# A change to a kernel

A Trainium2 kernel in raw Bass. Each change is traced through the code before it is run; then its result is given, and at the end why.

## The inputs

From the reference program:

~~~python
kernel_name = 'mk_vit_tower_cls_d1_tok_img768_r4_d9675c'
~~~

The reference program's inputs, by name, type and shape:

~~~text
x: float32 [128, 3, 64, 64]
cls_tok: float32 [1, 1, 192]
L0_tok_proj_weight: float32 [192, 3, 32, 32]
L0_tok_proj_bias: float32 [192]
L0_tok_pinv: float32 [256, 1024]
L0_attn_w_qkv: float32 [192, 576]
L0_attn_b_qkv: float32 [576]
L0_attn_w_out: float32 [192, 192]
L0_attn_b_out: float32 [192]
L0_ffn_in_weight: float32 [768, 192]
L0_ffn_in_bias: float32 [768]
L0_ffn_out_weight: float32 [768, 192]
~~~

## The kernel

This version passes the check below. Parts that the changes do not touch are left out, as marked.

~~~python
from contextlib import ExitStack
import concourse.bass as bass
from concourse import mybir
F32 = mybir.dt.float32
F32R = mybir.dt.float32r
ALU = mybir.AluOpType
ACT = mybir.ActivationFunctionType
AX = mybir.AxisListType
P = 128
E = 192
EH = E // 2
HEADS, DK = 12, 16
HH = HEADS // 2
B, C, PIX = 128, 3, 256
OLD = 1024
NP, NT = 16, 17
GB = 16
G = B // GB
GT = GB * NP
TILES = GT // P
QT = GB * NT
QW = QT + 32 - NT
SB = 8
STEPS = GB // SB
HK = HH * NT
HID = 768
HC = HID // P
# ... lines 28 to 31 left out
def vit_tower(nc, xt, wt, pinvt, pbias, cls, wqkv, bqkv, wout, bout, win, bin_, w2, ident, hmask, out_p, out_c):
    with ExitStack() as ctx:
# ... lines 34 to 47 left out
        bqkv_s = sb("bqkv_s", [EH, 6])
        wout_s = sb("wout_s", [EH, 2, E])
        bin_s = sb("bin_s", [P, HC])
        w2_s = sb("w2_s", [P, HC, E])
        pbias_s = sb("pbias_s", [P, E])
# ... lines 53 to 55 left out
        mask_s = sb("mask_s", [EH, HH])
        mhalf = sb("mhalf", [P, TILES + 1])
        x_s = sb("x_s", [P, 2, XC, GT])
        h_s = sb("h_s", [P, TILES, E])
        hcls = sb("hcls", [P, E])
        hb_s = sb("hb_s", [P, G, TILES, E])
# ... lines 62 to 66 left out
        xn1 = sb("xn1", [P, TILES, E])
        xn2 = sb("xn2", [P, TILES + 1, E])
        xs1 = sb("xs1", [P, TILES, 2, E], F32R)
        xs2 = sb("xs2", [P, TILES + 1, 2, E], F32R)
        xT1 = sb("xT1", [P, 3, GT], F32R)
        xT2 = sb("xT2", [P, 3, GT + P], F32R)
        qT = sb("qT", [EH, 2, 2, QW])
        kT = sb("kT", [EH, 2, QT])
        vT = sb("vT", [EH, 2, QT])
        kbd = sb("kbd", [EH, 2, 2, GB, HK])
        vm = sb("vm", [EH, 2, 2, GB, HK])
        vbd = sb("vbd", [HK, 2, 2, 4, EH])
# ... lines 79 to 84 left out
        cx = sb("cx", [P, 2, E])
        cT = sb("cT", [EH, 2, 2, GT])
        cTc = sb("cTc", [EH, 2, B])
        h2 = sb("h2", [P, 2, TILES, E])
        h2c = sb("h2c", [P, E])
        win_raw = wt_s[:, 0:4, :].rearrange("p a b -> p (a b)").rearrange("p (c h) -> p c h", c=3)
        gl = wt_s[:, 4:8, :].rearrange("p a b -> p (a b)").rearrange("p (c h) -> p c h", c=HC)
        os_ = sb("os", [P, 2, TILES, E])
        osc = sb("osc", [P, E])
# ... lines 94 to 101 stand in the diff
        out_done = [sem("out_done0"), sem("out_done1"), sem("out_done2")]
        pe_fold, pe_embed, pe_t1, pe_qkv, pe_s, pe_pt, pe_vbd, pe_pv, pe_ct, pe_o, pe_t2, pe_f1, pe_f2 = map(sem, (
            "pe_fold", "pe_embed", "pe_t1", "pe_qkv", "pe_s", "pe_pt", "pe_vbd", "pe_pv", "pe_ct", "pe_o", "pe_t2",
            "pe_f1", "pe_f2"))
        pe_cls_t, pe_cls_qkv = sem("pe_cls_t"), sem("pe_cls_qkv")
        act_x1, act_qkv, act_exp, act_pt, act_vbd, act_ct, act_x2, act_g, act_hi1, act_hi2, act_w = map(sem, (
            "act_x1", "act_qkv", "act_exp", "act_pt", "act_vbd", "act_ct", "act_x2", "act_g", "act_hi1", "act_hi2",
            "act_w"))
        act_cls_x, act_cls_hi, act_cls_qkv = map(sem, ("act_cls_x", "act_cls_hi", "act_cls_qkv"))
        dve_fold, dve_h, dve_xn, dve_lo, dve_k, dve_v, dve_sub, dve_cx, dve_h2, dve_xn2, dve_lo2, dve_out = map(sem, (
            "dve_fold", "dve_h", "dve_xn", "dve_lo", "dve_k", "dve_v", "dve_sub", "dve_cx", "dve_h2", "dve_xn2",
            "dve_lo2", "dve_out"))
        dve_ve, dve_chain, dve_cls_xn, dve_cls_lo, dve_init, dve_w = map(sem, (
            "dve_ve", "dve_chain", "dve_cls_xn", "dve_cls_lo", "dve_init", "dve_w"))
        pool_rstd, pool_hb = sem("pool_rstd"), sem("pool_hb")
        ITER = range(-2, G + 1)
        order = [("cls", 0)]
        for i in ITER:
            if i >= 1:
                order.append(("ln2", i - 1))
            if i + 2 < G:
                order.append(("ln1", i + 2))
        nth = {what: n + 1 for n, what in enumerate(order)}
        block = ctx.enter_context(nc.Block())
        @block.sync
        def _(sp):
            def load_x(g):
                if g >= 2:
                    sp.wait_ge(pe_embed, TILES * (g - 1))
                sp.dma_start(x_s[:, g % 2], xt[g]).then_inc(x_in[g % 2], 16)
            for k in range(OC):
                sp.dma_start(wt_s[:, k], wt[:, k]).then_inc(w_in[k], 16)
                if k % 2 == 0:
# ... lines 135 to 145 stand in the diff
                if g + 5 < G:
                    load_x(g + 5)
                sp.wait_ge(dve_out, TILES * (g + 1))
                sp.dma_start(out_p[g], os_[:, g % 2]).then_inc(out_done[g % 2], 16)
            sp.wait_ge(dve_out, TILES * G + 1)
            sp.dma_start(out_c, osc[:]).then_inc(out_done[2], 16)
            sp.wait_ge(out_done[0], 16 * (G // 2))
            sp.wait_ge(out_done[1], 16 * (G // 2))
            sp.wait_ge(out_done[2], 16)
        @block.tensor
        def _(pe):
            def mm(out, lhsT, rhs, start, stop):
                return pe.matmul(out, lhsT, rhs, start=start, stop=stop)
            def split_product(out, hi, lo, cols, xT, n):
                mm(out, hi[:, 0, cols], xT[:, 0, 0:n], True, False)
                mm(out, lo[:, 0, cols], xT[:, 0, 0:n], False, False)
                mm(out, lo[0:E - P, 1, cols], xT[0:E - P, 1, 0:n], False, False)
                mm(out, hi[:, 1, cols], xT[:, 1, 0:n], False, False)
                return mm(out, hi[:, 2, cols], xT[:, 2, 0:n], False, True)
            def fold(k):
                pe.wait_ge(w_in[k], 32 if k % 2 == 0 else 16)
                for ph in range(2):
                    for n in range(2):
                        last = mm(fold_ps[2 * ph + n][:, 0:288], pinv_s[:, k, ph * P:(ph + 1) * P],
                                  wt_s[:, k, n * 288:(n + 1) * 288], k == 0, k == OC - 1)
                        if k == OC - 1:
                            last.then_inc(pe_fold, 1)
            def embed(g, t, bank):
                if t == 0:
                    pe.wait_ge(x_in[g % 2], 16 * (g // 2 + 1))
                for c in range(XC):
                    last = mm(bank[:, 0:E], x_s[:, g % 2, c, t * P:(t + 1) * P], wf[:, c % 2, c // 2, :],
                              c == 0, c == XC - 1)
                last.then_inc(pe_embed, 1)
            def turn(bank, xs, t):
                src = xs[:, t].rearrange("p a e -> p (a e)")
                for c in range(3):
                    last = pe.transpose(bank[:, c * P:(c + 1) * P].bitcast(F32R), src[:, c * P:(c + 1) * P], id_r[:, :])
                return last
            def project(bank, f, n, at=0):
                for m in range(2):
                    last = split_product(bank[0:EH, at + m * n:at + (m + 1) * n], wqkv_hi, wqkv_lo,
                                         slice(f * E + m * EH, f * E + (m + 1) * EH), xT1, n)
                return last
            def scores(s):
                g = s // STEPS
                pe.wait_ge(dve_k, g + 1)
                if s >= 1:
                    pe.wait_ge(dve_sub, s)
                for tl in range(2):
                    for j in range(4):
                        b = (s % STEPS) * SB + tl * 4 + j
                        for hf in range(2):
                            last = mm(s_ps[32 * j:32 * j + 32, tl * 204 + hf * HK:tl * 204 + (hf + 1) * HK],
                                      qT[:, g % 2, hf, b * NT:b * NT + 32], kbd[:, g % 2, hf, b, :], True, True)
                last.then_inc(pe_s, 1)
            def v_blocks(s, q):
                g, n = s // STEPS, 4 * s + q
                tl, hf = q // 2, q % 2
                if q == 0:
                    pe.wait_ge(dve_v, g + 1)
                if n >= 2:
                    pe.wait_ge(act_vbd, n - 1)
                for j in range(4):
                    b = (s % STEPS) * SB + tl * 4 + j
                    last = pe.transpose(v_ps[q % 2][0:HK, j * EH:(j + 1) * EH], vm[:, g % 2, hf, b, :],
                                        id_s[0:EH, 0:EH])
                last.then_inc(pe_vbd, 1)
            def p_transposes(s):
                pe.wait_ge(act_exp, s + 1)
                if s >= 1:
                    pe.wait_ge(act_ct, s)
                for tl in range(2):
                    for hf in range(2):
                        last = pe.transpose(a_ps[0:HK, (tl * 2 + hf) * P:(tl * 2 + hf + 1) * P],
                                            pexp[:, tl, hf * HK:(hf + 1) * HK], id_s[:, :])
                last.then_inc(pe_pt, 1)
            def pv(s):
                pe.wait_ge(act_pt, s + 1)
                pe.wait_ge(act_vbd, 4 * s + 4)
                for tl in range(2):
                    for hf in range(2):
                        for j in range(4):
                            last = mm(a_ps[32 * j:32 * j + 32, tl * E + hf * EH:tl * E + (hf + 1) * EH],
                                      pT[:, tl, hf, 32 * j:32 * j + 32], vbd[:, tl, hf, j, :], True, True)
                last.then_inc(pe_pv, 1)
            def c_transposes(s):
                pe.wait_ge(dve_cx, s + 1)
                for tl in range(2):
                    for hf in range(2):
                        last = pe.transpose(a_ps[0:EH, (hf * 2 + tl) * P:(hf * 2 + tl + 1) * P],
                                            cx[:, tl, hf * EH:(hf + 1) * EH], id_s[:, :])
                last.then_inc(pe_ct, 1)
            def out_proj(bank, lhs, t):
                for kc in range(2):
                    last = mm(bank[:, 0:E], lhs[:, kc, t * P:(t + 1) * P], wout_s[:, kc, :], kc == 0, kc == 1)
                last.then_inc(pe_o, 1)
            def ffn1(bank, f):
                for m in range(2):
                    last = split_product(bank[:, m * GT:(m + 1) * GT], win_hi, win_lo,
                                         slice((2 * f + m) * P, (2 * f + m + 1) * P), xT2, GT)
                last.then_inc(pe_f1, 1)
            def ffn2(bank, t):
                for c in range(HC):
                    last = mm(bank[:, 0:E], gl[:, c, t * P:(t + 1) * P], w2_s[:, c, :], c == 0, c == HC - 1)
                last.then_inc(pe_f2, 1)
            for k in range(4):
                fold(k)
            pe.wait_ge(dve_cls_lo, 1)
            turn(d_ps[0], xs1, 0).then_inc(pe_cls_t, 1)
            fold(4)
            fold(5)
            pe.wait_ge(act_cls_x, 1)
            pe.wait_ge(dve_w, 1)
            for f in range(3):
                last = project(d_ps[1], f, GB, at=f * 2 * GB)
            last.then_inc(pe_cls_qkv, 1)
# ... lines 263 to 330 stand in the diff
                        pe.wait_ge(dve_h, TILES * a + 2)
                    turn(d_ps[1], xs2, 0)
                    if prj:
                        pe.wait_ge(act_qkv, 3 * p + 1)
# ... lines 335 to 344 stand in the diff
                        pe.wait_ge(dve_w, 2)
# ... lines 346 to 389 stand in the diff
        @block.scalar
        def _(act):
            act.dma_start(hcls[:], cls.partition_broadcast(P)).then_inc(cls_in, 16)
            act.dma_start(wqkv_raw[:], wqkv).then_inc(wqkv_in, 16)
            for dst, src in ((id_s[:], ident), (mask_s[:], hmask), (bqkv_s[:], bqkv),
                             (pbias_s[:], pbias.partition_broadcast(P)), (bout_s[:], bout.partition_broadcast(P))):
                act.dma_start(dst, src).then_inc(small_in, 16)
            def exp(s):
                act.wait_ge(dve_sub, s + 1)
                if s >= 1:
                    act.wait_ge(pe_pt, s)
                act.activation(pexp[:], ssub[:], ACT.Exp, scale=SCALE).then_inc(act_exp, 1)
            def p_out(s):
                act.wait_ge(pe_pt, s + 1)
                act.activation(pT[:].rearrange("p a b q -> p (a b q)"), a_ps[0:HK, :], ACT.Copy).then_inc(act_pt, 1)
            def v_out(s, q):
                n = 4 * s + q
                act.wait_ge(pe_vbd, n + 1)
                if q == 0 and s >= 1:
                    act.wait_ge(pe_pv, s)
                act.activation(vbd[:, q // 2, q % 2].rearrange("p j e -> p (j e)"),
                               v_ps[q % 2][0:HK, 0:4 * EH], ACT.Copy).then_inc(act_vbd, 1)
            def c_out(s):
                g = s // STEPS
                act.wait_ge(pe_ct, s + 1)
                if s % STEPS == 0 and g >= 2:
                    act.wait_ge(pe_o, TILES * (g - 1))
                src = a_ps[0:EH, :].rearrange("p (h b q) -> p h b q", h=2, q=32)
                dst = cT[:, g % 2, :, (s % STEPS) * P:(s % STEPS + 1) * P].rearrange("p h (b q) -> p h b q", q=NP)
                act.activation(dst, src[:, :, :, 0:NP], ACT.Copy)
                act.activation(cTc[:, :, s * SB:(s + 1) * SB], src[:, :, :, NP], ACT.Copy).then_inc(act_ct, 1)
            def with_bias(f, m, src, dst):
                return act.activation(dst, src, ACT.Identity, bias=bqkv_s[:, 2 * f + m:2 * f + m + 1])
            def images(f, r, m):
                return (qT[:, r, m, 0:QT], kT[:, m, :], vT[:, m, :])[f].rearrange("p (b t) -> p b t", t=NT)
            def qkv_out(g, f):
                act.wait_ge(pe_qkv, 3 * g + f + 1)
                if f == 0 and g >= 2:
                    act.wait_ge(pe_s, STEPS * (g - 1))
# ... lines 429 to 435 stand in the diff
                return act.activation(xT[:, :, t * P:(t + 1) * P],
                                      bank[:, 0:3 * P].rearrange("p (c t) -> p c t", c=3), ACT.Copy)
            def high(xs, xn, n):
                return act.activation(xs[:, 0:n, 0, :], xn[:, 0:n, :], ACT.Copy)
            def gelu(g, f):
                act.wait_ge(pe_f1, 3 * g + f + 1)
                if f == 0 and g >= 1:
                    act.wait_ge(pe_f2, TILES * g)
                for m in range(2):
                    last = act.activation(gl[:, 2 * f + m, 0:GT], d_ps[(3, 0, 1)[f]][:, m * GT:(m + 1) * GT],
                                          ACT.Gelu, bias=bin_s[:, 2 * f + m:2 * f + m + 1])
                last.then_inc(act_g, 1)
# ... lines 448 to 450 left out
            high(xs1, xn1, 1).then_inc(act_cls_hi, 1)
            act.wait_ge(wqkv_in, 16)
            act.activation(wqkv_hi[:], wqkv_raw[:], ACT.Copy).then_inc(act_w, 1)
            act.wait_ge(pe_cls_t, 1)
            turn_out(d_ps[0], xT1, 0).then_inc(act_cls_x, 1)
            act.wait_ge(dve_init, 1)
            act.wait_ge(pe_cls_qkv, 1)
            for f in range(3):
                for m in range(2):
                    for r in range(2 if f == 0 else 1):
# ... lines 461 to 504 stand in the diff
                    act.activation(win_hi[:], win_raw, ACT.Copy).then_inc(act_w, 1)
                if fin:
                    act.wait_ge(pe_t2, d + 1)
                    if d >= 1:
# ... lines 509 to 536 stand in the diff
            for c in range(HC):
                act.wait_ge(pe_f1, 3 * (G - 1) + c + 1)
                act.activation(gl[:, c, :], tail_ps[c][:, 0:GT + P], ACT.Gelu,
                               bias=bin_s[:, c:c + 1]).then_inc(act_g, 1)
        @block.vector
        def _(dve):
            linked = [0]
            def link(ins):
# ... lines 545 to 547 left out
            def stats(src, ln, n):
                for t in range(n):
                    link(dve.bn_stats(st[:, ln, t, :], src(t)))
                for t in range(n):
                    ins = dve.bn_aggr(mv[:, ln, t, :], st[:, ln, t, :])
                link(ins)
                dve.tensor_scalar(ve[:, ln, 0:n], mv[:, ln, 0:n, 1], EPS, None, ALU.add).then_inc(dve_ve, 1)
            def normalise(src, dst, ln, n, what):
                dve.wait_ge(pool_rstd, nth[what])
                for t in range(n):
                    ins = dve.tensor_scalar(dst[:, t, :], src(t), mv[:, ln, t, 0:1], rstd[:, ln, t:t + 1],
                                            ALU.subtract, ALU.mult)
                return ins
            def low(xs, xn, n):
                return dve.tensor_tensor(xs[:, 0:n, 1, :], xn[:, 0:n, :], xs[:, 0:n, 0, :].bitcast(F32), ALU.subtract)
            def softmax_top(s):
                dve.wait_ge(pe_s, s + 1)
                sc = s_ps[:, 0:2 * HEADS * NT].rearrange("p (h k) -> p h k", k=NT)
                link(dve.tensor_reduce(smax[:], sc, AX.X, ALU.max))
                if s >= 1:
                    dve.wait_ge(act_exp, s)
                dve.tensor_tensor(ssub[:].rearrange("p a (h k) -> p (a h) k", k=NT), sc,
                                  smax[:].unsqueeze(2).to_broadcast([P, 2 * HEADS, NT]),
                                  ALU.subtract).then_inc(dve_sub, 1)
            def softmax_sum(s):
                dve.wait_ge(act_exp, s + 1)
                link(dve.tensor_reduce(ssum[:], pexp[:].rearrange("p a (h k) -> p (a h) k", k=NT), AX.X, ALU.add))
                dve.reciprocal(rinv[:], ssum[:]).then_inc(dve_chain, 1)
                linked[0] += 1
                return linked[0]
            def context(s, summed):
                dve.wait_ge(pe_pv, s + 1)
                dve.wait_ge(dve_chain, summed)
                if s >= 1:
                    dve.wait_ge(pe_ct, s)
                dve.tensor_tensor(cx[:].rearrange("p a (h d) -> p (a h) d", d=DK),
                                  a_ps[:, 0:2 * E].rearrange("p (h d) -> p h d", d=DK),
                                  rinv[:].unsqueeze(2).to_broadcast([P, 2 * HEADS, DK]),
                                  ALU.mult).then_inc(dve_cx, 1)
            def masks(g, src, dst, f, done):
                dve.wait_ge(act_qkv, 3 * g + f + 1)
                if g >= 2:
                    if f == 1:
                        dve.wait_ge(pe_s, STEPS * (g - 1))
                    else:
                        dve.wait_ge(pe_vbd, 4 * STEPS * (g - 1))
                for h in range(HH):
                    ins = dve.tensor_scalar(
                        dst[:, g % 2, :, :, h * NT:(h + 1) * NT].rearrange("p a b t -> p (a b) t"),
                        src[:].rearrange("p a (b t) -> p (a b) t", t=NT), mask_s[:, h:h + 1], None, ALU.mult)
# ... lines 598 to 604 left out
            stats(lambda t: hcls[:], 0, 1)
            normalise(lambda t: hcls[:], xn1, 0, 1, ("cls", 0)).then_inc(dve_cls_xn, 1)
            dve.wait_ge(act_cls_hi, 1)
            low(xs1, xn1, 1).then_inc(dve_cls_lo, 1)
            dve.wait_ge(act_w, 1)
            dve.tensor_tensor(wqkv_lo[:], wqkv_raw[:, 0:2], wqkv_hi[:, 0:2].bitcast(F32),
                              ALU.subtract).then_inc(dve_w, 1)
            for n in range(4):
                dve.wait_ge(pe_fold, n + 1)
# ... lines 614 to 627 stand in the diff
                        dve.wait_ge(pe_o, TILES * d + t + 1)
                        dve.tensor_tensor(h2[:, d % 2, t, :], d_ps[t][:, 0:E], hb_s[:, d, t, :],
# ... lines 630 to 696 stand in the diff
            normalise(lambda t: last_h2[t], xn2, 1, TILES + 1, ("ln2", d)).then_inc(dve_xn2, 1)
# ... lines 698 to 708 stand in the diff
                pool.wait_ge(dve_ve, nth[what])
                pool.tensor_tensor(rstd[:, ln, 0:n], ve[:, ln, 0:n], mhalf[:, 0:n], ALU.pow).then_inc(pool_rstd, 1)
            pool.wait_ge(dve_init, 1)
            inverse_root(0, 1, ("cls", 0))
            pool.wait_ge(small_in, 16 * 5)
            pool.wait_ge(cls_in, 16)
            pool.tensor_tensor(hbcls[:], hcls[:], bout_s[:], ALU.add)
            for i in ITER:
                a, d = i + 2, i - 1
                if d >= 0:
                    inverse_root(1, TILES + (d == G - 1), ("ln2", d))
                if a < G:
                    inverse_root(0, TILES, ("ln1", a))
                    pool.tensor_tensor(hb_s[:, a], h_s[:], bout_s[:].unsqueeze(1).to_broadcast([P, TILES, E]),
                                       ALU.add).then_inc(pool_hb, 1)
def kernel(x, cls_tok, L0_tok_proj_weight, L0_tok_proj_bias, L0_tok_pinv, L0_attn_w_qkv, L0_attn_b_qkv,
# ... lines 725 to 732 left out
    xp = np.asarray(x).reshape(G, GB, C, 4, 16, 4, 16).transpose(0, 2, 4, 6, 1, 3, 5)
    xp = xp.reshape(G, XC, P, GT).transpose(0, 2, 1, 3)
    wt = np.asarray(L0_tok_proj_weight).reshape(E, C, OC, P).transpose(3, 2, 1, 0).reshape(P, OC, C * E)
    pinvt = np.asarray(L0_tok_pinv).reshape(PIX, OC, P).transpose(2, 1, 0)
    arrays = {
# ... lines 738 to 740 left out
        "bqkv": lay(np.asarray(L0_attn_b_qkv).reshape(6, EH).T),
        "wout": lay(np.asarray(L0_attn_w_out).reshape(2, EH, E).transpose(1, 0, 2)),
# ... lines 743 to 751 left out
    out_p = nc.dram_tensor("out_p", [G, P, TILES, E], F32, kind="ExternalOutput").ap()
# ... lines 753 to 755 left out
    patches = np.asarray(r["out_p"]).transpose(0, 2, 1, 3).reshape(B, NP, E)
    return np.concatenate([np.asarray(r["out_c"]).reshape(B, 1, E), patches], axis=1)
~~~

## The check

Each version is built for the chip and then run in the instruction-level simulator with its race detector on. The run must end, and the outputs must be finite and agree with the reference within bounds. A version can fail by a data race, a semaphore race, a deadlock, NaN or inf, wrong values, a read of memory that it has not written, or a refusal by the build. The simulator fills memory that was never written with NaN and refuses most reads of bytes that still belong to an earlier tile.

## Change 1, to the kernel above

~~~diff
--- before.py
+++ after.py
@@ -94,8 +94,13 @@
         d_ps = [pb("d0"), pb("d1"), pb("d2"), pb("d3")]
         s_ps, a_ps = pb("s_ps"), pb("a_ps")
         v_ps = [pb("v0"), pb("v1")]
-        tail_ps = [d_ps[1], d_ps[2], s_ps, a_ps, d_ps[0], d_ps[3]]
+        tail_ps = [d_ps[0], d_ps[1], s_ps, a_ps, d_ps[2], d_ps[3]]
+        last_ps = [v_ps[0], v_ps[1], d_ps[0]]
         fold_ps = [s_ps, a_ps, v_ps[0], v_ps[1]]
+        def qkv_bank(p, f):
+            return d_ps[(2, 3, 0 if p else 1)[f]]
+        def turn_bank(p, t):
+            return d_ps[t + (2 if p else 0)]
         w_in = [sem(f"w_in{k}") for k in range(OC)]
         x_in = [sem("x_in0"), sem("x_in1")]
         cls_in, small_in, wqkv_in, late_in, win_in = map(sem, ("cls_in", "small_in", "wqkv_in", "late_in", "win_in"))
@@ -135,11 +140,11 @@
                     sp.dma_start(pinv_s[:, k:k + 2], pinvt[:, k:k + 2]).then_inc(w_in[k], 16)
             load_x(0)
             load_x(1)
+            load_x(2)
             sp.wait_ge(pe_fold, 4)
             sp.dma_start(win_raw, win).then_inc(win_in, 16)
             for dst, src in ((wout_s[:], wout), (bin_s[:], bin_), (w2_s[:], w2)):
                 sp.dma_start(dst, src).then_inc(late_in, 16)
-            load_x(2)
             load_x(3)
             load_x(4)
             for g in range(G):
@@ -263,68 +268,89 @@
             fold(6)
             fold(7)
             pe.wait_ge(dve_fold, 4)
-            for i in ITER:
-                att, prj, emb, fin = 0 <= i < G, 0 <= i + 1 < G, i + 2 < G, i >= 1
+            def project_group(p, f):
+                pe.wait_ge(act_x1, p + 1)
+                if f < 2 and p == 0:
+                    pe.wait_ge(dve_h, 2 * TILES)
+                project(qkv_bank(p, f), f, GT).then_inc(pe_qkv, 1)
+            def embed_group(a, t):
+                if t == 0 and a >= 3:
+                    pe.wait_ge(dve_h2, TILES * (a - 2))
+                if a == 0:
+                    pe.wait_ge(act_cls_qkv, 1)
+                if a == 2 and t == 1:
+                    pe.wait_ge(act_qkv, 3)
+                embed(a, t, d_ps[t + (2 if a == 1 else 0)])
+            def turn_group(p):
+                pe.wait_ge(dve_lo, p + 1)
+                if p == 0:
+                    pe.wait_ge(dve_h, TILES)
+                if p >= 3:
+                    pe.wait_ge(dve_out, TILES * (p - 2))
+                turn(turn_bank(p, 0), xs1, 0)
+                turn(turn_bank(p, 1), xs1, 1).then_inc(pe_t1, 1)
+            def second_ffn(e, t):
+                if t == 0:
+                    pe.wait_ge(act_g, 3 * e + 3)
+                ffn2(d_ps[2 + t], t)
+            for a in range(2):
+                for t in range(TILES):
+                    embed_group(a, t)
+            turn_group(0)
+            for f in range(3):
+                project_group(0, f)
+            for i in range(G):
+                prj, emb, fin = i + 1 < G, i + 2 < G, i >= 1
                 p, a, d = i + 1, i + 2, i - 1
                 s0, s1 = STEPS * i, STEPS * i + 1
-                if i == G:
-                    break
-                if fin:
+                if i == 0:
+                    embed_group(a, 0)
+                    embed_group(a, 1)
+                scores(s0)
+                if i >= 1:
+                    c_transposes(s0 - 1)
+                if i >= 2:
+                    second_ffn(i - 2, 0)
+                if i == 0:
+                    turn_group(p)
+                v_blocks(s0, 0)
+                v_blocks(s0, 1)
+                if i >= 2:
+                    second_ffn(i - 2, 1)
+                if i == 0:
+                    project_group(p, 0)
+                if fin:
+                    if d == 0:
+                        pe.wait_ge(late_in, 16 * 3)
                     pe.wait_ge(act_ct, STEPS * (d + 1))
-                if att:
-                    scores(s0)
-                if fin:
-                    if d >= 1:
-                        pe.wait_ge(act_g, 3 * d)
-                    else:
-                        pe.wait_ge(late_in, 16 * 3)
                     out_proj(d_ps[0], cT[:, d % 2], 0)
                     out_proj(d_ps[1], cT[:, d % 2], 1)
-                if att:
-                    v_blocks(s0, 0)
-                    v_blocks(s0, 1)
-                if prj and i >= 0:
-                    pe.wait_ge(dve_lo, p + 1)
-                    if d >= 1:
-                        pe.wait_ge(dve_out, TILES * d)
-                    turn(d_ps[2], xs1, 0)
-                    turn(d_ps[3], xs1, 1).then_inc(pe_t1, 1)
-                if att:
-                    v_blocks(s0, 2)
-                    v_blocks(s0, 3)
-                if emb:
-                    if fin:
-                        pe.wait_ge(dve_h2, TILES * d + 2)
-                    if i == -2:
-                        pe.wait_ge(act_cls_qkv, 1)
-                    if i == 0:
-                        pe.wait_ge(act_qkv, 3)
-                    embed(a, 0, d_ps[0] if i != -1 else d_ps[2])
-                if att:
-                    p_transposes(s0)
-                if emb:
-                    embed(a, 1, d_ps[1] if i != -1 else d_ps[3])
-                if prj and i < 0:
-                    pe.wait_ge(dve_lo, p + 1)
-                    pe.wait_ge(dve_h, TILES)
-                    turn(d_ps[0], xs1, 0)
-                    turn(d_ps[1], xs1, 1).then_inc(pe_t1, 1)
-                if att:
-                    pv(s0)
-                if prj:
-                    pe.wait_ge(act_x1, p + 1)
-                    if i < 0:
-                        pe.wait_ge(dve_h, 2 * TILES)
-                    project(d_ps[2], 0, GT).then_inc(pe_qkv, 1)
-                    project(d_ps[3], 1, GT).then_inc(pe_qkv, 1)
-                if att:
-                    c_transposes(s0)
-                if prj:
+                v_blocks(s0, 2)
+                v_blocks(s0, 3)
+                if prj and i >= 1:
+                    turn_group(p)
+                p_transposes(s0)
+                if i == 0:
+                    project_group(p, 1)
+                if emb and i >= 1:
+                    embed_group(a, 0)
+                pv(s0)
+                if i == 0:
+                    pe.wait_ge(dve_h, TILES * a + 1)
+                    project_group(p, 2)
+                if emb and i >= 1:
+                    embed_group(a, 1)
+                if prj and i >= 1:
+                    project_group(p, 0)
+                    project_group(p, 1)
+                c_transposes(s0)
+                if prj and i >= 1:
                     if emb:
                         pe.wait_ge(dve_h, TILES * a + 1)
-                    elif fin:
+                    else:
                         pe.wait_ge(dve_h2, TILES * d + 1)
-                    project(d_ps[0], 2, GT).then_inc(pe_qkv, 1)
+                    project_group(p, 2)
+                scores(s1)
                 if fin:
                     pe.wait_ge(dve_lo2, d + 1)
                     if emb:
@@ -335,10 +361,8 @@
                     else:
                         pe.wait_ge(dve_out, TILES * d)
                     turn(d_ps[2], xs2, 1).then_inc(pe_t2, 1)
-                if att:
-                    scores(s1)
-                    v_blocks(s1, 0)
-                    v_blocks(s1, 1)
+                v_blocks(s1, 0)
+                v_blocks(s1, 1)
                 if fin:
                     pe.wait_ge(act_x2, d + 1)
                     if d == 0:
@@ -346,44 +370,38 @@
                     if prj:
                         pe.wait_ge(act_qkv, 3 * p + 2)
                     ffn1(d_ps[3], 0)
-                if att:
-                    v_blocks(s1, 2)
-                    v_blocks(s1, 3)
+                v_blocks(s1, 2)
+                v_blocks(s1, 3)
                 if fin:
                     if prj:
                         pe.wait_ge(act_qkv, 3 * p + 3)
                     ffn1(d_ps[0], 1)
-                if att:
-                    p_transposes(s1)
+                p_transposes(s1)
                 if fin:
                     ffn1(d_ps[1], 2)
-                if att:
-                    pv(s1)
-                if fin:
-                    pe.wait_ge(act_g, 3 * d + 3)
-                    ffn2(d_ps[2], 0)
-                if att:
-                    c_transposes(s1)
-                if fin:
-                    ffn2(d_ps[3], 1)
+                pv(s1)
+            c_transposes(STEPS * G - 1)
             pe.wait_ge(act_g, 3 * (G - 1))
+            second_ffn(G - 2, 0)
             pe.wait_ge(act_ct, STEPS * G)
             out_proj(d_ps[0], cT[:, (G - 1) % 2], 0)
             out_proj(d_ps[1], cT[:, (G - 1) % 2], 1)
-            pe.wait_ge(dve_out, TILES * (G - 1))
-            out_proj(d_ps[2], cTc, 0)
+            out_proj(s_ps, cTc, 0)
+            second_ffn(G - 2, 1)
             pe.wait_ge(dve_lo2, G)
-            turn(d_ps[3], xs2, 0)
-            turn(v_ps[0], xs2, 1)
-            turn(v_ps[1], xs2, 2).then_inc(pe_t2, 1)
+            turn(v_ps[0], xs2, 0)
+            turn(v_ps[1], xs2, 1)
+            turn(a_ps, xs2, 2).then_inc(pe_t2, 1)
             pe.wait_ge(act_x2, G)
             for c in range(HC):
+                if c == 4:
+                    pe.wait_ge(dve_out, TILES * (G - 1))
                 split_product(tail_ps[c][:, 0:GT + P], win_hi, win_lo, slice(c * P, (c + 1) * P), xT2,
                               GT + P).then_inc(pe_f1, 1)
             for c in range(HC):
                 pe.wait_ge(act_g, 3 * (G - 1) + c + 1)
                 for t in range(TILES + 1):
-                    last = mm((v_ps[0], v_ps[1], d_ps[1])[t][:, 0:E], gl[:, c, t * P:(t + 1) * P], w2_s[:, c, :],
+                    last = mm(last_ps[t][:, 0:E], gl[:, c, t * P:(t + 1) * P], w2_s[:, c, :],
                               c == 0, c == HC - 1)
                     if c == HC - 1:
                         last.then_inc(pe_f2, 1)
@@ -429,7 +447,7 @@
                 if f > 0 and g >= 1:
                     act.wait_ge((dve_k, dve_v)[f - 1], g)
                 for m in range(2):
-                    src = d_ps[(2, 3, 0)[f]][0:EH, m * GT:(m + 1) * GT].rearrange("p (b t) -> p b t", t=NP)
+                    src = qkv_bank(g, f)[0:EH, m * GT:(m + 1) * GT].rearrange("p (b t) -> p b t", t=NP)
                     last = with_bias(f, m, src, images(f, g % 2, m)[:, :, 0:NP])
                 last.then_inc(act_qkv, 1)
             def turn_out(bank, xT, t):
@@ -461,44 +479,62 @@
                         last = with_bias(f, m, d_ps[1][0:EH, (2 * f + m) * GB:(2 * f + m + 1) * GB],
                                          images(f, r, m)[:, :, NP])
             last.then_inc(act_cls_qkv, 1)
-            for i in ITER:
-                att, prj, emb, fin = 0 <= i < G, 0 <= i + 1 < G, i + 2 < G, i >= 1
+            def turned_1(p):
+                act.wait_ge(pe_t1, p + 1)
+                if p >= 1:
+                    act.wait_ge(pe_qkv, 3 * p)
+                for t in range(TILES):
+                    last = turn_out(turn_bank(p, t), xT1, t)
+                last.then_inc(act_x1, 1)
+            def high_1(a):
+                act.wait_ge(dve_xn, a + 1)
+                if a >= 1:
+                    act.wait_ge(pe_t1, a)
+                high(xs1, xn1, TILES).then_inc(act_hi1, 1)
+            high_1(0)
+            turned_1(0)
+            qkv_out(0, 0)
+            qkv_out(0, 1)
+            high_1(1)
+            qkv_out(0, 2)
+            for i in range(G):
+                prj, emb, fin = i + 1 < G, i + 2 < G, i >= 1
                 p, a, d = i + 1, i + 2, i - 1
                 s0, s1 = STEPS * i, STEPS * i + 1
-                if i == G:
-                    break
-                if att:
+                if i >= 1:
+                    c_out(s0 - 1)
+                if i == 0:
+                    turned_1(p)
+                    exp(s0)
+                    v_out(s0, 0)
+                    v_out(s0, 1)
+                else:
                     v_out(s0, 0)
                     v_out(s0, 1)
                     exp(s0)
-                if prj:
-                    act.wait_ge(pe_t1, p + 1)
-                    if p >= 1:
-                        act.wait_ge(pe_qkv, 3 * p)
-                    for t in range(TILES):
-                        last = turn_out(d_ps[t + (2 if i >= 0 else 0)], xT1, t)
-                    last.then_inc(act_x1, 1)
-                if att:
-                    v_out(s0, 2)
-                    v_out(s0, 3)
+                v_out(s0, 2)
+                v_out(s0, 3)
+                if prj and i >= 1:
+                    turned_1(p)
+                if i == 0:
+                    qkv_out(p, 0)
+                p_out(s0)
+                if i == 0:
+                    high_1(a)
+                    qkv_out(p, 1)
+                    qkv_out(p, 2)
                 if fin:
                     act.wait_ge(dve_xn2, d + 1)
                     if d >= 1:
                         act.wait_ge(pe_t2, d)
                     high(xs2, xn2, TILES).then_inc(act_hi2, 1)
-                if att:
-                    p_out(s0)
-                if prj:
+                if prj and i >= 1:
                     qkv_out(p, 0)
                     qkv_out(p, 1)
-                if att:
-                    c_out(s0)
-                if emb:
-                    act.wait_ge(dve_xn, a + 1)
-                    if a >= 1:
-                        act.wait_ge(pe_t1, a)
-                    high(xs1, xn1, TILES).then_inc(act_hi1, 1)
-                if prj:
+                c_out(s0)
+                if emb and i >= 1:
+                    high_1(a)
+                if prj and i >= 1:
                     qkv_out(p, 2)
                 if i == 0:
                     act.wait_ge(win_in, 16)
@@ -509,28 +545,23 @@
                         act.wait_ge(pe_f1, 3 * d)
                     turn_out(d_ps[1], xT2, 0)
                     turn_out(d_ps[2], xT2, 1).then_inc(act_x2, 1)
-                if att:
-                    v_out(s1, 0)
-                    v_out(s1, 1)
-                    exp(s1)
-                    v_out(s1, 2)
-                    v_out(s1, 3)
+                v_out(s1, 0)
+                v_out(s1, 1)
+                exp(s1)
+                v_out(s1, 2)
+                v_out(s1, 3)
+                p_out(s1)
                 if fin:
                     if d == 0:
                         act.wait_ge(late_in, 16 * 3)
-                    gelu(d, 0)
-                    gelu(d, 1)
-                if att:
-                    p_out(s1)
-                if fin:
-                    gelu(d, 2)
-                if att:
-                    c_out(s1)
+                    for f in range(3):
+                        gelu(d, f)
+            c_out(STEPS * G - 1)
             act.wait_ge(dve_xn2, G)
             act.wait_ge(pe_t2, G - 1)
             high(xs2, xn2, TILES + 1).then_inc(act_hi2, 1)
             act.wait_ge(pe_t2, G)
-            for t, bank in enumerate((d_ps[3], v_ps[0], v_ps[1])):
+            for t, bank in enumerate((v_ps[0], v_ps[1], a_ps)):
                 last = turn_out(bank, xT2, t)
             last.then_inc(act_x2, 1)
             act.wait_ge(pe_f2, TILES * (G - 1))
@@ -614,14 +645,58 @@
                 dve.tensor_copy(wf[:, n // 2].rearrange("p c e -> p (c e)")[:, (n % 2) * 288:(n % 2 + 1) * 288],
                                 fold_ps[n][:, 0:288]).then_inc(dve_fold, 1)
             dve.wait_ge(small_in, 16 * 5)
-            for i in ITER:
-                att, prj, emb, fin = 0 <= i < G, 0 <= i + 1 < G, i + 2 < G, i >= 1
+            def embedded(a, t):
+                dve.wait_ge(pe_embed, TILES * a + t + 1)
+                if a >= 1 and t == 0:
+                    dve.wait_ge(pool_hb, a)
+                dve.tensor_tensor(h_s[:, t, :], d_ps[t + (2 if a == 1 else 0)][:, 0:E], pbias_s[:],
+                                  ALU.add).then_inc(dve_h, 1)
+            def norm_stats_1(a):
+                dve.wait_ge(dve_h, TILES * (a + 1))
+                stats(lambda t: h_s[:, t, :], 0, TILES)
+            def norm_1(a):
+                if a >= 1:
+                    dve.wait_ge(act_hi1, a)
+                normalise(lambda t: h_s[:, t, :], xn1, 0, TILES, ("ln1", a)).then_inc(dve_xn, 1)
+            def low_1(a):
+                dve.wait_ge(dve_xn, a + 1)
+                dve.wait_ge(act_hi1, a + 1)
+                low(xs1, xn1, TILES).then_inc(dve_lo, 1)
+            def finished(e, t):
+                if e >= 2 and t == 0:
+                    dve.wait_ge(out_done[e % 2], 16 * (e // 2))
+                dve.wait_ge(pe_f2, TILES * e + t + 1)
+                dve.tensor_tensor(os_[:, e % 2, t, :], d_ps[2 + t][:, 0:E], h2[:, e % 2, t, :],
+                                  ALU.add).then_inc(dve_out, 1)
+            for t in range(TILES):
+                embedded(0, t)
+            norm_stats_1(0)
+            norm_1(0)
+            low_1(0)
+            for t in range(TILES):
+                embedded(1, t)
+            norm_stats_1(1)
+            norm_1(1)
+            dve.wait_ge(act_cls_qkv, 1)
+            masks(0, kT, kbd, 1, dve_k)
+            low_1(1)
+            masks(0, vT, vm, 2, dve_v)
+            for i in range(G):
+                prj, emb, fin = i + 1 < G, i + 2 < G, i >= 1
                 p, a, d = i + 1, i + 2, i - 1
                 s0, s1 = STEPS * i, STEPS * i + 1
-                if i == G:
-                    break
-                if att:
-                    softmax_top(s0)
+                softmax_top(s0)
+                if i == 0:
+                    embedded(a, 0)
+                    embedded(a, 1)
+                if i >= 2:
+                    finished(i - 2, 0)
+                summed = softmax_sum(s0)
+                if i >= 2:
+                    finished(i - 2, 1)
+                if i == 0:
+                    norm_stats_1(a)
+                    norm_1(a)
                 if fin:
                     dve.wait_ge(pool_hb, d + 1)
                     for t in range(TILES):
@@ -630,67 +705,42 @@
                                           ALU.add).then_inc(dve_h2, 1)
                     dve.wait_ge(dve_h2, TILES * (d + 1))
                     stats(lambda t: h2[:, d % 2, t, :], 1, TILES)
-                if att:
-                    summed = softmax_sum(s0)
-                if fin:
                     if d >= 1:
                         dve.wait_ge(act_hi2, d)
                     normalise(lambda t: h2[:, d % 2, t, :], xn2, 1, TILES, ("ln2", d)).then_inc(dve_xn2, 1)
                     dve.wait_ge(dve_xn2, d + 1)
-                if emb:
-                    for t in range(TILES):
-                        dve.wait_ge(pe_embed, TILES * a + t + 1)
-                        if a >= 1 and t == 0:
-                            dve.wait_ge(pool_hb, a)
-                        dve.tensor_tensor(h_s[:, t, :], d_ps[t + (2 if i == -1 else 0)][:, 0:E], pbias_s[:],
-                                          ALU.add).then_inc(dve_h, 1)
-                        if t == 0 and fin:
-                            dve.wait_ge(act_hi2, d + 1)
-                            low(xs2, xn2, TILES).then_inc(dve_lo2, 1)
-                elif fin:
+                if emb and i >= 1:
+                    embedded(a, 0)
+                context(s0, summed)
+                if fin:
                     dve.wait_ge(act_hi2, d + 1)
                     low(xs2, xn2, TILES).then_inc(dve_lo2, 1)
+                if emb and i >= 1:
+                    embedded(a, 1)
+                    norm_stats_1(a)
+                    norm_1(a)
+                if prj:
+                    masks(p, kT, kbd, 1, dve_k)
                 if emb:
-                    dve.wait_ge(dve_h, TILES * (a + 1))
-                    stats(lambda t: h_s[:, t, :], 0, TILES)
-                if att:
-                    context(s0, summed)
-                if emb:
-                    if a >= 1:
-                        dve.wait_ge(act_hi1, a)
-                    normalise(lambda t: h_s[:, t, :], xn1, 0, TILES, ("ln1", a)).then_inc(dve_xn, 1)
-                    dve.wait_ge(dve_xn, a + 1)
-                    dve.wait_ge(act_hi1, a + 1)
-                    low(xs1, xn1, TILES).then_inc(dve_lo, 1)
-                if prj:
-                    if i == -1:
-                        dve.wait_ge(act_cls_qkv, 1)
-                    masks(p, kT, kbd, 1, dve_k)
+                    low_1(a)
+                softmax_top(s1)
                 if i == 0:
                     dve.wait_ge(act_w, 2)
                     dve.tensor_tensor(win_lo[:], win_raw[:, 0:2], win_hi[:, 0:2].bitcast(F32),
                                       ALU.subtract).then_inc(dve_w, 1)
-                if att:
-                    softmax_top(s1)
-                    summed = softmax_sum(s1)
+                summed = softmax_sum(s1)
                 if prj:
                     masks(p, vT, vm, 2, dve_v)
-                if att:
-                    context(s1, summed)
-                if fin:
-                    if d >= 2:
-                        dve.wait_ge(out_done[d % 2], 16 * (d // 2))
-                    for t in range(TILES):
-                        dve.wait_ge(pe_f2, TILES * d + t + 1)
-                        dve.tensor_tensor(os_[:, d % 2, t, :], d_ps[2 + t][:, 0:E], h2[:, d % 2, t, :],
-                                          ALU.add).then_inc(dve_out, 1)
+                context(s1, summed)
+            finished(G - 2, 0)
             d = G - 1
             last_h2 = [h2[:, d % 2, 0, :], h2[:, d % 2, 1, :], h2c[:]]
             last_hb = [hb_s[:, d, 0, :], hb_s[:, d, 1, :], hbcls[:]]
             last_os = [os_[:, d % 2, 0, :], os_[:, d % 2, 1, :], osc[:]]
             for t in range(TILES + 1):
                 dve.wait_ge(pe_o, TILES * d + t + 1)
-                dve.tensor_tensor(last_h2[t], d_ps[t][:, 0:E], last_hb[t], ALU.add).then_inc(dve_h2, 1)
+                dve.tensor_tensor(last_h2[t], (d_ps[0], d_ps[1], s_ps)[t][:, 0:E], last_hb[t],
+                                  ALU.add).then_inc(dve_h2, 1)
             dve.wait_ge(dve_h2, TILES * G + 1)
             stats(lambda t: last_h2[t], 1, TILES + 1)
             dve.wait_ge(act_hi2, d)
@@ -698,11 +748,11 @@
             dve.wait_ge(dve_xn2, G)
             dve.wait_ge(act_hi2, G)
             low(xs2, xn2, TILES + 1).then_inc(dve_lo2, 1)
+            finished(G - 2, 1)
             dve.wait_ge(out_done[d % 2], 16 * (d // 2))
             for t in range(TILES + 1):
                 dve.wait_ge(pe_f2, TILES * d + t + 1)
-                dve.tensor_tensor(last_os[t], (v_ps[0], v_ps[1], d_ps[1])[t][:, 0:E], last_h2[t],
-                                  ALU.add).then_inc(dve_out, 1)
+                dve.tensor_tensor(last_os[t], last_ps[t][:, 0:E], last_h2[t], ALU.add).then_inc(dve_out, 1)
         @block.gpsimd
         def _(pool):
             def inverse_root(ln, n, what):
~~~

### Trace

1. Hunks in order, with G=8, TILES=2, STEPS=2.
- Banks: `tail_ps` becomes d0, d1, s, a, d2, d3; `last_ps` is v0, v1, d0; `qkv_bank` and `turn_bank` are new.
- SP: `load_x(2)` moves ahead of the `pe_fold` wait.
- PE: a new prologue embeds and projects group 0; `c_transposes(s1)` moves into the next trip; `ffn2` of group i-2 moves into trip i; the tail uses s_ps and a_ps.
- ACT: the bank for `qkv_out`, a prologue, reordered trips, `c_out(s0 - 1)` at the top of a trip, and the tail banks.
- DVE: helpers, a prologue, `finished(i-2, t)`, reordered trips, and the tail.

2. SP. `load_x(2)` waits for `pe_embed` 2, which `embed_group(0, *)` supplies without needing `win_raw`. The win DMA still follows `sp.wait_ge(pe_fold, 4)`. Later, `load_x(5)` needs `pe_embed` 8 (trip 1). `load_x(6)` is issued after `dve_out` 2 (trip 2), and embed 6 comes in trip 4. `load_x(7)` follows `dve_out` 4 (trip 3) for trip 5. No cycle.

3. Prologue banks. Embed 0 goes to d0/d1 after `act_cls_qkv` 1; the ACT reads of d0 and d1 for cls precede that increment. Embed 1 goes to d2/d3. `turn_group(0)` reuses d0/d1 after `dve_h` 2. Projections f=0,1 reuse d2/d3 after `dve_h` 4. f=2 uses d1 after `act_x1` 1, when ACT has read both turned banks. On DVE, `embedded(1, 0)` overwrites h_s after `pool_hb` 1, so Pool has read it.

4. Does the prologue cycle? DVE `masks(0, kT...)` needs `act_qkv` 2. ACT reaches `qkv_out(0, 1)` before `high_1(1)`, and PE's projections need only `act_x1` 1 and `dve_h` 4, both earlier. `low_1(1)` needs `act_hi1` 2; ACT's `high_1(1)` needs `dve_xn` 2 (before the masks) and `pe_t1` 1, which also covers the overwrite of xs1. `qkv_out(0, 2)` then gives 3 for the v mask. It drains.

5. Trip 0 banks. Embed (2,0) takes d0, already read under `act_x1` 1. Embed (2,1) takes d1 after `pe.wait_ge(act_qkv, 3)`, so `qkv_out(0, 2)` has finished there. `turn_group(1)` takes d2/d3, whose qkv reads also lie below 3. `project_group(1, 0)` and `(1, 1)` reuse d2/d3 after `act_x1` 2. f=2 takes d0 after `dve_h` 5. Each hand-over has a wait.

6. Trip 0 progress.
- ACT: turned_1(1), exp(0), four v_out, qkv_out(1,0), p_out(0), high_1(2), qkv_out(1,1), qkv_out(1,2), c_out(0).
- DVE: softmax_top(0), embedded(2,*), softmax_sum(0), norm_1(2), context(0), masks(1,k), low_1(2).

`high_1(2)` needs `dve_xn` 3, which precedes context. context(0) needs `pe_pv` 1; pv(0) needs `act_pt` 1, before high_1(2). `qkv_out(1, 2)` needs `pe_qkv` 6, which PE issues after pv(0) without waiting for context. c_out(0) needs `pe_ct` 1 from context(0). softmax_top(1) waits for `pe_s` 2, and PE's scores(1) waits for `dve_sub` 1. `act_w` 2 follows c_out(0). No cycle.

7. Deferred `c_transposes`. In trip 1 scores(2) needs `dve_k` 2 and `dve_sub` 2, both from trip 0's DVE, and c_transposes(1) needs `dve_cx` 2. DVE's context(1) waits for `pe_pv` 2 and `pe_ct` 1, issued in trip 0. ACT's c_out(1) opens trip 1. Is a_ps overwritten early? p_transposes(2) waits for `act_ct` 2, so no. cT slot 0 is rewritten by c_out(4) after `pe_o` 2.

8. Trip 1 d banks (p=2, a=3, d=0). out_proj on d0 follows `dve_v` 2 in v_blocks(2,0). That v mask waited for `act_qkv` 6, hence for the d0 read. For d1, `embedded(2, 1)` precedes `context(0)`, covered by `dve_cx` 1. Embed (3,0) waits for `dve_h2` 2, covering both out_proj banks. The xs2 turns wait for `dve_h` 8 (d1) and `act_qkv` 7 (d2); ffn1 waits for 8 (d3) and 9 (d0), then reuses d1 after `act_x2` 1.

9. Trip 1 progress. DVE does sum(2), h2, normalise ln2, embedded(3,0), context(2), low xs2, embedded(3,1), norm_1(3). PE does p_transposes(2), embed(3,0), pv(2), embed(3,1) in compatible order. ACT's p_out(2) precedes its wait for `dve_xn2` 1, so pv(2) is not held. `high_1(3)` needs `pe_embed` 8 only through DVE. gelu(0, *) after p_out(3) delays only later ffn2; PE's p_transposes(3) and third ffn1 do not need it.

10. Deferred ffn2, trip 2. `second_ffn(0, 0)` waits for `act_g` 3, freeing d3, d0 and d1; d2 was freed by `act_x2` 1. DVE's finished(0,*) reads d2/d3, and `turn_group(3)` waits for `dve_out` 2 before reusing them. h2 slot 0 is next written for d=2 in trip 3, after DVE's own wait for `dve_h2` 4 in trip 2, whose last increment follows finished(0). gl: gelu(1,0) waits for `pe_f2` 2. os_ reuse is guarded by `out_done`.

11. Pool order. DVE requests statistics as cls, ln1 0, 1, 2, then ln2 0, ln1 3, and so on. Pool's `order` is the same: i=0 gives ln1 2, i=1 gives ln2 0 then ln1 3. So `nth` matches. `context` waits on an older `dve_chain` value although stats add links; one in-order producer makes it a threshold.

12. Trips 6 and 7. At i=6 `emb` is false: project f=2 on d0 waits for `dve_h2` 11, the read of out_proj(5,0). `turn_group(7)` needs `dve_out` 10, given by finished(4). At i=7 the d2 turn waits for `dve_out` 12, given by finished(5,*) earlier in that trip; this also frees d3 for ffn1. d0/d1 are covered by `dve_lo2` 7.

13. Tail. second_ffn(6,0) needs `act_g` 21, from ACT at the end of trip 7. out_proj uses d0, d1 and s_ps; softmax_top(15) read s_ps before `dve_cx` 16. `act_ct` 16 covers cTc. Turns go to v0, v1, a_ps: `act_vbd` 64 and `act_ct` 16 cover them. second_ffn(6,1) precedes the `dve_lo2` 8 wait, while DVE postpones finished(6,1) past low: no cycle.

14. Tail ffn. d0, d1 and s_ps were read before `dve_lo2` 8; a_ps before `act_x2` 8. c=4 waits for `dve_out` 14, freeing d2 and d3. Final sums go to v0, v1 (`act_x2`) and d0, after `act_g` 22, the gelu read of `tail_ps[0]`. Each of the three accumulators has its own bank. ACT's `pe_f2` 14 comes from before the turns. DVE's three new reads match the writers' banks.

15. Weighing. No fault met. The riskiest access is `project_group(1, 2)` writing d0 beside the new embed of group 2; `pe.wait_ge(dve_h, TILES * a + 1)` closes it. A slip among so many transitive orders remains possible. The forecast is a pass.

Verdict before the run: it passes the check (chance of passing: 88 in 100).

### Result

The version passed the check.

## Why change 1 passed

A near version failed with a data race:

~~~text
PsumBankConflict: PSUM bank conflict (core 0): PE WRITE(d0) and the earlier DVE READ(d0) both use PSUM bank 0, partitions 0-31, and nothing orders them: the earlier instruction is DVE instruction #50 and engine PE is only synchronized with DVE instructions through #49.
Prior Instruction I-2882 : DVE TensorTensor wait:S[pool_hb]>=2 out=[dt.float32@h_s_set:[[384, 128], [1, 192]]] in=[dt.float32@d0_set:[[512, 128], [1, 192]], dt.float32@pbias_s_set:[[192, 128], [1, 192]]] op=AluOpType.add  update:S[dve_h]++1
[cut]
~~~

From that version to this one:

~~~diff
--- before.py
+++ after.py
@@ -337,4 +337,5 @@
                 pv(s0)
                 if i == 0:
+                    pe.wait_ge(dve_h, TILES * a + 1)
                     project_group(p, 2)
                 if emb and i >= 1:
~~~

In trip 0 bank d0 changes hands quickly. `embed_group(a, 0)` with a=2 fills it, DVE's `embedded(a, 0)` reads it, and `project_group(p, 2)` writes it again, since `qkv_bank(1, 2)` is `d_ps[0]`. PE and DVE are separate queues, so only a semaphore orders that read before the write. The line is `pe.wait_ge(dve_h, TILES * a + 1)`, a wait for 5: the four increments of groups 0 and 1, then the increment attached to this very read.

The near version differs by that line alone. Its message names a PE write and a DVE read of d0; the DVE instruction waits `S[pool_hb]>=2`, adds `pbias_s` and increments `dve_h`, which is `embedded(2, 0)`. PE was synchronized only through DVE #49, and the read is #50. Likely #49 is the subtract of `softmax_top(0)`, printed just before `embedded(a, 0)` and reaching PE through `act_exp` in `p_transposes(s0)`. The message does not name the PE instruction; `project_group(1, 2)` is likely, as the line stands directly before it.

The rule comes from the message and the Trainium skill's PSUM page: a TensorE write and a VectorE read of one bank and quadrant must be ordered. In trips 1 to 5 the same wait stands under `if emb:` before `project_group(p, 2)`; in trip 6 `pe.wait_ge(dve_h2, TILES * d + 1)` takes its place, and trip 7 projects nothing.

The trace in hindsight. The forecast was right. Step 5 decided it, with "f=2 takes d0 after `dve_h` 5", and step 15 singled out the same access; the near version's race confirms that choice. No step that bears on the verdict proved false. Step 9's "delays only later ffn2" is too narrow: ACT's later work, from `c_out(3)` at the top of trip 2, also queues behind these gelus, though no cycle follows. Step 11's remark on `dve_chain` leans on the body of `link`, which is left out. The pass settles, for the simulator, the doubts about bank hand-overs, the deferred `c_transposes` and `second_ffn`, and the tail; a run on a chip is not run.

To carry over. When a schedule change lets a matmul reuse a PSUM bank that another engine still reads, find the wait whose count includes that exact read; a wait reaching one instruction earlier on that engine is not enough.
